# Order of field transposes, batch sums and PSUM evacuations on the tensor and scalar engines, and the pacing of the gathers

A Trainium2 kernel in raw Bass, reviewed for correctness before it was run.

## The reference

~~~python
import numpy as np
import jax
import jax.numpy as jnp
def _softmax(x, axis=-1):
    return jax.nn.softmax(x, axis=axis)
def _gelu(x):
    return jax.nn.gelu(x, approximate=True)
def _silu(x):
    return jax.nn.silu(x)
def _sigmoid(x):
    return jax.nn.sigmoid(x)
def _layernorm(x, axis=-1, eps=1e-05):
    m = jnp.mean(x, axis=axis, keepdims=True)
    v = jnp.var(x, axis=axis, keepdims=True)
    return (x - m) / jnp.sqrt(v + eps)
def _scatter_add(tgt, idx, src, axis=0):
    return tgt.at[idx].add(src)
def _segment_sum(src, seg, n):
    return jax.ops.segment_sum(src, seg, n)
kernel_name = 'mk_dlrm_tower_d1_rec_r8_ffe6a9'
def setup_inputs(seed: int=0):
    np.random.seed(seed)
    _w = jnp.asarray
    def _rec_inputs():
        import jax
        import jax.numpy as jnp
        _tk = jax.random.key(seed)
        dense_ctx = jax.random.normal(jax.random.fold_in(_tk, 190), (1024, 16), jnp.float32)
        ids = jnp.stack([jax.random.randint(jax.random.fold_in(_tk, 200 + f), (1024,), 0, v, jnp.int32) for f, v in enumerate([1250, 1250, 1000, 125000, 12500, 12500, 1250, 125000, 125000, 1000, 1000, 12500, 12500, 12500, 1000, 1000, 1000, 1000, 1250, 1000, 1000, 1250, 1250, 1000, 1000, 12500, 12500, 1000, 1250, 12500, 1000, 1250])], axis=1)
        tbl_0 = 0.05 * jax.random.normal(jax.random.fold_in(_tk, 500 + 0), (1250, 64), jnp.float32)
        tbl_1 = 0.05 * jax.random.normal(jax.random.fold_in(_tk, 500 + 1), (1250, 64), jnp.float32)
        tbl_2 = 0.05 * jax.random.normal(jax.random.fold_in(_tk, 500 + 2), (1000, 64), jnp.float32)
        tbl_3 = 0.05 * jax.random.normal(jax.random.fold_in(_tk, 500 + 3), (125000, 64), jnp.float32)
        tbl_4 = 0.05 * jax.random.normal(jax.random.fold_in(_tk, 500 + 4), (12500, 64), jnp.float32)
        tbl_5 = 0.05 * jax.random.normal(jax.random.fold_in(_tk, 500 + 5), (12500, 64), jnp.float32)
        tbl_6 = 0.05 * jax.random.normal(jax.random.fold_in(_tk, 500 + 6), (1250, 64), jnp.float32)
        tbl_7 = 0.05 * jax.random.normal(jax.random.fold_in(_tk, 500 + 7), (125000, 64), jnp.float32)
        tbl_8 = 0.05 * jax.random.normal(jax.random.fold_in(_tk, 500 + 8), (125000, 64), jnp.float32)
        tbl_9 = 0.05 * jax.random.normal(jax.random.fold_in(_tk, 500 + 9), (1000, 64), jnp.float32)
        tbl_10 = 0.05 * jax.random.normal(jax.random.fold_in(_tk, 500 + 10), (1000, 64), jnp.float32)
        tbl_11 = 0.05 * jax.random.normal(jax.random.fold_in(_tk, 500 + 11), (12500, 64), jnp.float32)
        tbl_12 = 0.05 * jax.random.normal(jax.random.fold_in(_tk, 500 + 12), (12500, 64), jnp.float32)
        tbl_13 = 0.05 * jax.random.normal(jax.random.fold_in(_tk, 500 + 13), (12500, 64), jnp.float32)
        tbl_14 = 0.05 * jax.random.normal(jax.random.fold_in(_tk, 500 + 14), (1000, 64), jnp.float32)
        tbl_15 = 0.05 * jax.random.normal(jax.random.fold_in(_tk, 500 + 15), (1000, 64), jnp.float32)
        tbl_16 = 0.05 * jax.random.normal(jax.random.fold_in(_tk, 500 + 16), (1000, 64), jnp.float32)
        tbl_17 = 0.05 * jax.random.normal(jax.random.fold_in(_tk, 500 + 17), (1000, 64), jnp.float32)
        tbl_18 = 0.05 * jax.random.normal(jax.random.fold_in(_tk, 500 + 18), (1250, 64), jnp.float32)
        tbl_19 = 0.05 * jax.random.normal(jax.random.fold_in(_tk, 500 + 19), (1000, 64), jnp.float32)
        tbl_20 = 0.05 * jax.random.normal(jax.random.fold_in(_tk, 500 + 20), (1000, 64), jnp.float32)
        tbl_21 = 0.05 * jax.random.normal(jax.random.fold_in(_tk, 500 + 21), (1250, 64), jnp.float32)
        tbl_22 = 0.05 * jax.random.normal(jax.random.fold_in(_tk, 500 + 22), (1250, 64), jnp.float32)
        tbl_23 = 0.05 * jax.random.normal(jax.random.fold_in(_tk, 500 + 23), (1000, 64), jnp.float32)
        tbl_24 = 0.05 * jax.random.normal(jax.random.fold_in(_tk, 500 + 24), (1000, 64), jnp.float32)
        tbl_25 = 0.05 * jax.random.normal(jax.random.fold_in(_tk, 500 + 25), (12500, 64), jnp.float32)
        tbl_26 = 0.05 * jax.random.normal(jax.random.fold_in(_tk, 500 + 26), (12500, 64), jnp.float32)
        tbl_27 = 0.05 * jax.random.normal(jax.random.fold_in(_tk, 500 + 27), (1000, 64), jnp.float32)
        tbl_28 = 0.05 * jax.random.normal(jax.random.fold_in(_tk, 500 + 28), (1250, 64), jnp.float32)
        tbl_29 = 0.05 * jax.random.normal(jax.random.fold_in(_tk, 500 + 29), (12500, 64), jnp.float32)
        tbl_30 = 0.05 * jax.random.normal(jax.random.fold_in(_tk, 500 + 30), (1000, 64), jnp.float32)
        tbl_31 = 0.05 * jax.random.normal(jax.random.fold_in(_tk, 500 + 31), (1250, 64), jnp.float32)
        _rk = jax.random.fold_in(_tk, 7)
        W_top1 = 0.0441942 * jax.random.normal(jax.random.fold_in(_tk, 801), (512, 512), jnp.float32)
        W_top2 = 0.0441942 * jax.random.normal(jax.random.fold_in(_tk, 802), (512, 256), jnp.float32)
        W_top3 = 0.0625 * jax.random.normal(jax.random.fold_in(_tk, 803), (256, 1), jnp.float32)
        b_top1 = jnp.zeros((512,), jnp.float32)
        b_top2 = jnp.zeros((256,), jnp.float32)
        return (dense_ctx, ids, tbl_0, tbl_1, tbl_2, tbl_3, tbl_4, tbl_5, tbl_6, tbl_7, tbl_8, tbl_9, tbl_10, tbl_11, tbl_12, tbl_13, tbl_14, tbl_15, tbl_16, tbl_17, tbl_18, tbl_19, tbl_20, tbl_21, tbl_22, tbl_23, tbl_24, tbl_25, tbl_26, tbl_27, tbl_28, tbl_29, tbl_30, tbl_31, W_top1, b_top1, W_top2, b_top2, W_top3)
    dense_ctx, ids, tbl_0, tbl_1, tbl_2, tbl_3, tbl_4, tbl_5, tbl_6, tbl_7, tbl_8, tbl_9, tbl_10, tbl_11, tbl_12, tbl_13, tbl_14, tbl_15, tbl_16, tbl_17, tbl_18, tbl_19, tbl_20, tbl_21, tbl_22, tbl_23, tbl_24, tbl_25, tbl_26, tbl_27, tbl_28, tbl_29, tbl_30, tbl_31, W_top1, b_top1, W_top2, b_top2, W_top3 = _rec_inputs()
    def _L0_rec_setup():
        import jax, jax.numpy as jnp
        import numpy as np
        BATCH = 256
        NUM_FIELDS = 32
        EMBED = 64
        NPAIRS = NUM_FIELDS * (NUM_FIELDS - 1) // 2
        ROW, COL = np.triu_indices(NUM_FIELDS, k=1)
        ROW = jnp.asarray(ROW)
        COL = jnp.asarray(COL)
        key = jax.random.key(seed)
        k1, k2 = jax.random.split(key)
        emb_inputs = jax.random.normal(k1, (BATCH, NUM_FIELDS, EMBED), dtype=jnp.float32)
        fan_in = NPAIRS * EMBED
        fan_out = EMBED * EMBED
        std = float(np.sqrt(2.0 / (fan_in + fan_out)))
        kernel = jax.random.normal(k2, (EMBED, NPAIRS, EMBED), dtype=jnp.float32) * std
        return {'emb_inputs': emb_inputs, 'kernel': kernel}
    _L0_rec_all = _L0_rec_setup()
    _L0_rec_in = {k: v for k, v in _L0_rec_all.items() if k in ('kernel',)}
    del _L0_rec_all
    return {'dense_ctx': dense_ctx, 'ids': ids, 'tbl_0': tbl_0, 'tbl_1': tbl_1, 'tbl_2': tbl_2, 'tbl_3': tbl_3, 'tbl_4': tbl_4, 'tbl_5': tbl_5, 'tbl_6': tbl_6, 'tbl_7': tbl_7, 'tbl_8': tbl_8, 'tbl_9': tbl_9, 'tbl_10': tbl_10, 'tbl_11': tbl_11, 'tbl_12': tbl_12, 'tbl_13': tbl_13, 'tbl_14': tbl_14, 'tbl_15': tbl_15, 'tbl_16': tbl_16, 'tbl_17': tbl_17, 'tbl_18': tbl_18, 'tbl_19': tbl_19, 'tbl_20': tbl_20, 'tbl_21': tbl_21, 'tbl_22': tbl_22, 'tbl_23': tbl_23, 'tbl_24': tbl_24, 'tbl_25': tbl_25, 'tbl_26': tbl_26, 'tbl_27': tbl_27, 'tbl_28': tbl_28, 'tbl_29': tbl_29, 'tbl_30': tbl_30, 'tbl_31': tbl_31, 'W_top1': W_top1, 'b_top1': b_top1, 'W_top2': W_top2, 'b_top2': b_top2, 'W_top3': W_top3, 'L0_rec_kernel': _L0_rec_in['kernel']}
def reference(dense_ctx, ids, tbl_0, tbl_1, tbl_2, tbl_3, tbl_4, tbl_5, tbl_6, tbl_7, tbl_8, tbl_9, tbl_10, tbl_11, tbl_12, tbl_13, tbl_14, tbl_15, tbl_16, tbl_17, tbl_18, tbl_19, tbl_20, tbl_21, tbl_22, tbl_23, tbl_24, tbl_25, tbl_26, tbl_27, tbl_28, tbl_29, tbl_30, tbl_31, W_top1, b_top1, W_top2, b_top2, W_top3, L0_rec_kernel):
    import jax
    import jax.numpy as jnp
    def _L0_rec_ref(emb_inputs, kernel):
        import jax, jax.numpy as jnp
        import numpy as np
        BATCH = 256
        NUM_FIELDS = 32
        EMBED = 64
        NPAIRS = NUM_FIELDS * (NUM_FIELDS - 1) // 2
        ROW, COL = np.triu_indices(NUM_FIELDS, k=1)
        ROW = jnp.asarray(ROW)
        COL = jnp.asarray(COL)
        p = emb_inputs[:, ROW]
        q = emb_inputs[:, COL]
        kp = jnp.einsum('bpj,ipj->bpi', p, kernel)
        outputs = jnp.sum(kp * q, axis=-1)
        return outputs[:, None, :]
    e = jnp.stack([tbl_0[ids[:, 0]], tbl_1[ids[:, 1]], tbl_2[ids[:, 2]], tbl_3[ids[:, 3]], tbl_4[ids[:, 4]], tbl_5[ids[:, 5]], tbl_6[ids[:, 6]], tbl_7[ids[:, 7]], tbl_8[ids[:, 8]], tbl_9[ids[:, 9]], tbl_10[ids[:, 10]], tbl_11[ids[:, 11]], tbl_12[ids[:, 12]], tbl_13[ids[:, 13]], tbl_14[ids[:, 14]], tbl_15[ids[:, 15]], tbl_16[ids[:, 16]], tbl_17[ids[:, 17]], tbl_18[ids[:, 18]], tbl_19[ids[:, 19]], tbl_20[ids[:, 20]], tbl_21[ids[:, 21]], tbl_22[ids[:, 22]], tbl_23[ids[:, 23]], tbl_24[ids[:, 24]], tbl_25[ids[:, 25]], tbl_26[ids[:, 26]], tbl_27[ids[:, 27]], tbl_28[ids[:, 28]], tbl_29[ids[:, 29]], tbl_30[ids[:, 30]], tbl_31[ids[:, 31]]], axis=1)
    z = _L0_rec_ref(e, L0_rec_kernel)
    z = z.reshape(z.shape[0], -1)
    h = jnp.concatenate([z, dense_ctx], axis=1)
    h = jnp.maximum(h @ W_top1 + b_top1, 0.0)
    h = jnp.maximum(h @ W_top2 + b_top2, 0.0)
    y = h @ W_top3
    return y
_drawn_inputs = setup_inputs
def setup_inputs(seed=0):
    import zlib
    import numpy as np
    out = dict(_drawn_inputs(seed))
    spreads = {'b_top1': (0.0, 0.1), 'b_top2': (0.0, 0.1)}
    factors = {'tbl_0': 8.0,
     'tbl_1': 8.0,
     'tbl_2': 8.0,
     'tbl_3': 8.0,
     'tbl_4': 8.0,
     'tbl_5': 8.0,
     'tbl_6': 8.0,
     'tbl_7': 8.0,
     'tbl_8': 8.0,
     'tbl_9': 8.0,
     'tbl_10': 8.0,
     'tbl_11': 8.0,
     'tbl_12': 8.0,
     'tbl_13': 8.0,
     'tbl_14': 8.0,
     'tbl_15': 8.0,
     'tbl_16': 8.0,
     'tbl_17': 8.0,
     'tbl_18': 8.0,
     'tbl_19': 8.0,
     'tbl_20': 8.0,
     'tbl_21': 8.0,
     'tbl_22': 8.0,
     'tbl_23': 8.0,
     'tbl_24': 8.0,
     'tbl_25': 8.0,
     'tbl_26': 8.0,
     'tbl_27': 8.0,
     'tbl_28': 8.0,
     'tbl_29': 8.0,
     'tbl_30': 8.0,
     'tbl_31': 8.0,
     'L0_rec_kernel': 8.0}
    for name, (base, spread) in spreads.items():
        noise = np.random.default_rng([zlib.crc32(name.encode()), seed]).standard_normal(out[name].shape)
        drawn = base * np.exp(spread * noise) if base else spread * noise
        out[name] = jnp.asarray(drawn.astype(out[name].dtype))
    for name, factor in factors.items():
        out[name] = (out[name] * factor).astype(out[name].dtype)
    return out
~~~

## The kernel before

This version passed the check below.

~~~python
import numpy as np
import concourse.bass as bass
import concourse.mybir as mybir
F32 = mybir.dt.float32
I32 = mybir.dt.int32
ALU = mybir.AluOpType
ACT = mybir.ActivationFunctionType
BATCH, FIELDS, EMBED, DENSE = 1024, 32, 64, 16
HID1, HID2 = 512, 256
P = 128
HALVES = 2
ROWS = BATCH // HALVES
BLOCKS = BATCH // P
GROUPS = FIELDS // 2
FOURS = FIELDS // 4
TILES = FIELDS * (FIELDS - 1) // 4
SLOTS = TILES // 2
FC = (2 * TILES + DENSE) // P
CHUNK_TILES = P // 2
N1, N2 = HID1 // P, HID2 // P
K_LOAD = 8
K_AHEAD = 3
KP_RING = 3
PROD_RING = 15
LAG = 7
RAW_RING = 4
WIDTH = 256
STAGES = (1, 2, 2, 2)
LAST = len(STAGES) - 1
STAGES_PER_HALF = ROWS // WIDTH
BATCH_UNITS = (8, 8)
FIRST_BATCH_UNITS = (4, 4, 4, 4)
MIX0_ODD, GROUP_AT, MIX0_EVEN, MIX1_AT, MIX1_RING = 0, 1, 2 * GROUPS + 1, 2 * GROUPS + 2, 4
PLACES = MIX1_AT + MIX1_RING
def mixed_fields(m, i):
    if m % 2 == 0:
        return (4 * m, 4 * m + 3) if i == 0 else (4 * m + 1, 4 * m + 3)
    return (4 * m + 2, 4 * m + 1) if i == 0 else (4 * m + 2, 4 * m)
def slot_order():
    order = []
    for k in range(2, GROUPS):
        for a in range(2 * (k // 2)):
            order.append(((2 * a, (k, None)), (2 * a + 1, (k, None))))
        if k >= 5 and (k % 4 == 1 or k == GROUPS - 1):
            m = 2 * ((k - 5) // 4) if k < GROUPS - 1 else FOURS - 2
            order.append(((4 * m, (2 * m + 1, None)), (4 * m + 1, (0, m))))
            order.append(((4 * m + 4, (0, m + 1)), (4 * m + 5, (2 * m + 3, None))))
            if m % 4 == 2:
                order.append(((4 * m - 6, (1, m - 2)), (4 * m - 1, (1, m - 1))))
                order.append(((4 * m + 2, (1, m)), (4 * m + 7, (1, m + 1))))
    return order
SLOT = slot_order()
assert len(SLOT) == SLOTS
assert all(a[0] % 2 == 0 and b[0] % 2 == 1 for a, b in SLOT)
def partners(tile):
    factor, m = tile[1]
    return (2 * factor, 2 * factor + 1) if m is None else mixed_fields(m, factor)
TILE = [tile for slot in SLOT for tile in slot]
assert len({frozenset((tile[0], f)) for tile in TILE for f in partners(tile)}) == 2 * TILES
def group_place(st, k):
    return GROUP_AT + GROUPS * (st % 2) + k
def mixed_place(i, m):
    if i == 0:
        return MIX0_ODD if m % 2 else MIX0_EVEN
    return MIX1_AT + m % MIX1_RING
def factor_place(st, tile):
    factor, m = tile[1]
    return group_place(st, factor) if m is None else mixed_place(factor, m)
def groups_of(tile):
    owner, (factor, m) = tile
    return [owner // 2, factor] if m is None else [owner // 2, 2 * m, 2 * m + 1]
LOOKUP = (0, 1, 2)
SMALL, SMALL_C = 1000, 8
HOT_PAUSE = 4
HOT_UNITS = 2 * SMALL_C * WIDTH // (2 * ROWS)
WARM = 9
HOT_FIRST, HOT_LAST_AT = 3, 0
SPILL_AT = (1, 3)
PACE = 6
DENSE_AT = 24
UNIT_SLOTS = ROWS // WIDTH
UNIT = [(st, s) for st in range(len(STAGES)) for s in range(0, SLOTS, UNIT_SLOTS)]
UNITS = len(UNIT)
CHUNK_UNITS = CHUNK_TILES // (2 * UNIT_SLOTS)
def unit_slots(u):
    return range(UNIT[u][1], UNIT[u][1] + UNIT_SLOTS)
def unit_at(st, s):
    return (st * SLOTS + s) // UNIT_SLOTS
def batches():
    out = []
    for st in range(len(STAGES)):
        for c in range(0, SLOTS // UNIT_SLOTS, CHUNK_UNITS):
            first, end = c, min(c + CHUNK_UNITS, SLOTS // UNIT_SLOTS)
            for n in BATCH_UNITS if c or st else FIRST_BATCH_UNITS:
                out.append((st, unit_at(st, 0) + first, min(n, end - first)))
                first += out[-1][2]
            assert first == end
    return out
BATCHES = batches()
BATCH_OF = [b for b, (st, u, n) in enumerate(BATCHES) for i in range(n)]
def batch_tiles(b):
    st, first, n = BATCHES[b]
    return [(2 * s + q, u, i, q) for u in range(first, first + n) for i, s in enumerate(unit_slots(u))
            for q in range(2)]
def summed_behind(b):
    st, first, n = BATCHES[b + 1]
    return first + min(LAG, n) - 1
def runs():
    out = [[]]
    for u in range(UNITS):
        out[-1].append(u)
        if BATCH_OF[u] and u == summed_behind(BATCH_OF[u] - 1):
            out.append([])
    return out
def one_factor(u):
    st = UNIT[u][0]
    return len({factor_place(st, tile) for x in unit_slots(u) for tile in SLOT[x]}) == 1
def spilled_units():
    return [run[i] for run in runs()[1:-1] for i in SPILL_AT if i + KP_RING < len(run)]
SPILLED = spilled_units()
DVE_ORDER = [u for run in runs() for u in [u for u in run if u not in SPILLED] + [u for u in run if u in SPILLED]]
DONE_AT = {u: i + 1 for i, u in enumerate(DVE_ORDER)}
def done_through(n):
    return max(DONE_AT[u] for u in range(n))
def chunk_end(st, c):
    t = min((c + 1) * CHUNK_TILES, TILES) - 1
    return BATCH_OF[unit_at(st, t // 2)]
def mix_unit(st, m):
    k = min(2 * m + 2, GROUPS - 1)
    return unit_at(st, next(s for s in range(SLOTS) if SLOT[s][0][1] == (k, None))) + 2
def mixed_free(st, m):
    places = [mixed_place(i, m) for i in range(2)]
    before = [u for u in range(mix_unit(st, m)) for s in unit_slots(u) for tile in SLOT[s]
              if tile[1][1] is not None and mixed_place(*tile[1]) in places]
    return done_through(max(before) + 1) if before else 0
def gather_order():
    gathers, events = [], []
    for st, n in enumerate(STAGES):
        for k in range(0, GROUPS, n):
            first = len(gathers)
            if st or k not in LOOKUP:
                gathers += [(g, st) for g in range(k, k + n)]
            events.append((st, k, n, range(first, len(gathers))))
    return gathers, events
GATHER, EVENT = gather_order()
EVENT_OF = [e for e, (st, k, n, raws) in enumerate(EVENT) for r in raws]
def lookup_of(e):
    st, k, n, raws = EVENT[e]
    return LOOKUP.index(k) if st == 0 and k in LOOKUP else None
def group_event(st, k):
    return next(e for e, (s, first, n, raws) in enumerate(EVENT) if s == st and first <= k < first + n)
TRANSPOSE_AT = [0, 0, 0, 1, 2, 4, 7, 10, 13, 16, 20, 22, 27, 30, 35, 38, 43, 50, 55, 62, 69, 77, 85, 93, 101, 109,
                117, 124, 131, 139, 147, 155, 163, 171, 179, 186, 193, 201, 209, 217]
assert len(TRANSPOSE_AT) == len(EVENT)
assert all(TRANSPOSE_AT[group_event(UNIT[u][0], g)] <= u
           for u in range(UNITS) for s in unit_slots(u) for tile in SLOT[s] for g in groups_of(tile))
def gather_unit(r):
    if r < RAW_RING:
        return 0
    e = EVENT_OF[r - RAW_RING]
    st, k, n, raws = EVENT[e]
    return TRANSPOSE_AT[e] + PACE if n == 2 and r - RAW_RING == raws[1] else 0
def events_at(u):
    return [e for e in range(len(EVENT)) if TRANSPOSE_AT[e] == u]
def fours_at(u):
    return [m for m in range(FOURS) if mix_unit(UNIT[u][0], m) == u]
def feature_place(t, n):
    c, i = divmod(t, CHUNK_TILES)
    return c, 32 * (i % 4) + 2 * (i // 4) + n
def dense_row(n):
    used = 2 * (TILES - (FC - 1) * CHUNK_TILES) // 4
    return 32 * (n // (32 - used)) + used + n % (32 - used)
def pairwise_tower(nc, dense, ids, hot_ids, row_no, small, tables, kd, ident_in, sel_in, w1, b1, w2, b2, w3, out):
    from contextlib import ExitStack
    ctx = ExitStack()
    with ctx:
        def sb(name, shape, dt=F32):
            return ctx.enter_context(nc.sbuf_tensor(name, shape, dt))
        def sem(name):
            return ctx.enter_context(nc.semaphore(name))
        ids_sb = sb("ids_sb", [P, BLOCKS, FIELDS], I32)
        raw = sb("raw", [P, RAW_RING, 2, 2, EMBED])
        pair = sb("pair", [P, PLACES, WIDTH])
        k_sb = sb("k_sb", [P, SLOTS, P])
        prod = sb("prod", [P, PROD_RING, 2, ROWS])
        z_sb = sb("z_sb", [P, FC, BATCH])
        w3_sb = sb("w3_sb", [P, N2, 32])
        hot_ids_sb = sb("hot_ids_sb", [P, len(LOOKUP), 2 * WIDTH], I32)
        row_sb = sb("row_sb", [P, SMALL_C])
        b1_sb = sb("b1_sb", [P, N1])
        b2_sb = sb("b2_sb", [P, N2])
        ident = sb("ident", [P, P])
        ones_sel = sb("ones_sel", [P, 64])
        T_SLOTS = len(LOOKUP) * 2 * SMALL_C * EMBED // P
        table_sb = k_sb[:, SLOTS - T_SLOTS:SLOTS, :].rearrange("p a n -> p (a n)").rearrange(
            "p (i n c e) -> p i n c e", i=len(LOOKUP), n=2, c=SMALL_C)
        def hot(i, c):
            return prod[:, HOT_UNITS * i + c // 2, c % 2, :]
        W_SLOTS = (FC * HID1 + N1 * HID2) // P
        w1_sb = k_sb[:, 0:FC * N1, :].rearrange("p (c a) n -> p c (a n)", c=FC)
        w2_sb = k_sb[:, FC * N1:W_SLOTS, :].rearrange("p (c a) n -> p c (a n)", c=N1)
        h1_sb = prod[:, 0:4, :, :].rearrange("p (h a) b n -> p h (a b) n", h=HALVES)
        h2_sb = prod[:, 4:6, :, :]
        y_sb = prod[:, 6, 0, :]
        kp = [ctx.enter_context(nc.psum_tensor(f"kp{i}", [P, 2, ROWS], F32)) for i in range(KP_RING)]
        z_ps = ctx.enter_context(nc.psum_tensor("z_ps", [P, WIDTH], F32))
        tr_ps = ctx.enter_context(nc.psum_tensor("tr_ps", [P, ROWS], F32))
        K_LOADS = [(0, K_LOAD // 2), (K_LOAD // 2, K_LOAD)]
        K_LOADS += [(j, min(j + K_LOAD, SLOTS)) for j in range(K_LOAD, SLOTS, K_LOAD)]
        K_LOAD_AT = {first: j for j, (first, end) in enumerate(K_LOADS)}
        ids_in = sem("ids_in")
        ids_rest_in = sem("ids_rest_in")
        zeros_ready = sem("zeros_ready")
        consts_in = sem("consts_in")
        row_no_in = sem("row_no_in")
        hot_ids_in = [sem(f"hot_ids_in{i}") for i in range(len(LOOKUP))]
        table_in = [sem(f"table_in{i}") for i in range(len(LOOKUP))]
        table_rest_in = [sem(f"table_rest_in{i}") for i in range(len(LOOKUP))]
        hot_ready = sem("hot_ready")
        raw_in = [sem(f"raw_in{i}") for i in range(RAW_RING)]
        k_in = [sem(f"k_in{j}") for j in range(len(K_LOADS))]
        weights_in = sem("weights_in")
        dense_in = sem("dense_in")
        transposed = sem("transposed")
        evacuated = sem("evacuated")
        mixed_copied = sem("mixed_copied")
        mixed_in = [sem(f"mixed_in{i}") for i in range(MIX1_RING)]
        kp_done = sem("kp_done")
        prod_done = sem("prod_done")
        spilled = sem("spilled")
        reduced = sem("reduced")
        z_out = sem("z_out")
        z_last = sem("z_last")
        mlp_done = sem("mlp_done")
        mlp_out = sem("mlp_out")
        y_stored = sem("y_stored")
        def event_ps(e):
            return z_ps if e == 1 else tr_ps
        MLP = [(1, h, n) for h in range(HALVES) for n in range(N1)]
        MLP += [(2, h, n) for h in range(HALVES) for n in range(N2)] + [(3, 0, 0)]
        def mlp_at(layer, h, n):
            return MLP.index((layer, h, n))
        def mixed_use(st, m):
            return st * (FOURS // MIX1_RING) + m // MIX1_RING
        block = ctx.enter_context(nc.Block())
        @block.sync
        def _(sp):
            def load_k(j):
                first, end = K_LOADS[j]
                sp.dma_start(k_sb[:, first:end, :], kd[:, first:end, :]).then_inc(k_in[j], 16)
            def mix_across(st, m):
                sp.wait_ge(evacuated, group_event(st, 2 * m) + 1)
                if mixed_free(st, m):
                    sp.wait_ge(prod_done, mixed_free(st, m))
                low, high = slice(0, 64), slice(64, 128)
                to, of = (low, high) if m % 2 == 0 else (high, low)
                sp.dma_start(pair[to, mixed_place(1, m), :], pair[of, group_place(st, 2 * m), :]).then_inc(mixed_in[m % MIX1_RING], 16)
            def load_hot_ids(i):
                sp.dma_start(hot_ids_sb[:, i, :],
                             hot_ids[i:i + 1, :].broadcast_to([P, 2 * WIDTH])).then_inc(hot_ids_in[i], 16)
            def load_tables(i):
                half = SMALL_C // 2
                sp.dma_start(table_sb[:, i, :, 0:half, :], small[:, i, :, 0:half, :]).then_inc(table_in[i], 16)
                sp.dma_start(table_sb[:, i, :, half:, :], small[:, i, :, half:, :]).then_inc(table_rest_in[i], 16)
            load_hot_ids(0)
            sp.dma_start(row_sb[:, :], row_no).then_inc(row_no_in, 16)
            load_tables(0)
            for i in range(1, len(LOOKUP)):
                load_hot_ids(i)
                load_tables(i)
            load_k(0)
            for i in range(len(LOOKUP)):
                sp.wait_ge(table_in[i], 16)
                sp.wait_ge(table_rest_in[i], 16)
            for j in range(1, K_AHEAD):
                load_k(j)
            for u in range(UNITS):
                st, s = UNIT[u]
                for m in fours_at(u):
                    mix_across(st, m)
                if u == DENSE_AT:
                    sp.wait_ge(kp_done, u + 1)
                    sp.dma_start(z_sb[:, FC - 1, :], dense).then_inc(dense_in, 16)
                if st == 0 and s in K_LOAD_AT and K_LOAD_AT[s] + K_AHEAD < len(K_LOADS):
                    sp.wait_ge(kp_done, u + 1)
                    load_k(K_LOAD_AT[s] + K_AHEAD)
                if st == LAST and s == W_SLOTS:
                    sp.wait_ge(kp_done, u)
                    sp.dma_start(w1_sb, w1).then_inc(weights_in, 16)
                    sp.dma_start(w2_sb, w2).then_inc(weights_in, 16)
                    sp.dma_start(w3_sb[:, :, :], w3).then_inc(weights_in, 16)
                    sp.dma_start(b1_sb[:, :], b1).then_inc(weights_in, 16)
                    sp.dma_start(b2_sb[:, :], b2).then_inc(weights_in, 16)
        @block.gpsimd
        def _(pool):
            nc.gpsimd.memset(z_sb[:, 0, 0:WIDTH], 0.0).then_inc(zeros_ready, 1)
            pool.wait_ge(ids_in, 16)
            for r, (g, b) in enumerate(GATHER):
                if b and not GATHER[r - 1][1]:
                    pool.wait_ge(ids_rest_in, 16)
                if r >= RAW_RING and EVENT_OF[r - RAW_RING] != (EVENT_OF[r - RAW_RING - 1] if r > RAW_RING else None):
                    pool.wait_ge(transposed, EVENT_OF[r - RAW_RING] + 1)
                if gather_unit(r):
                    pool.wait_ge(kp_done, gather_unit(r))
                for i in range(2):
                    for n in range(2):
                        f = 2 * g + n
                        nc.gpsimd.indirect_dma_start(
                            raw[:, r % RAW_RING, i, n, :], None, tables[f],
                            bass.IndirectOffsetOnAxis(ap=ids_sb[:, 2 * b + i, f:f + 1], axis=0),
                        ).then_inc(raw_in[r % RAW_RING], 16)
        @block.scalar
        def _(act):
            act.dma_start(ids_sb[:, 0:WIDTH // P, :], ids[:, 0:WIDTH // P, :]).then_inc(ids_in, 16)
            act.dma_start(ident[:, :], ident_in).then_inc(consts_in, 16)
            act.dma_start(ones_sel[:, :], sel_in).then_inc(consts_in, 16)
            act.dma_start(ids_sb[:, WIDTH // P:, :], ids[:, WIDTH // P:, :]).then_inc(ids_rest_in, 16)
            def evacuate(e):
                st, k, n, raws = EVENT[e]
                if st >= 2 and k == 0:
                    act.wait_ge(prod_done, done_through(unit_at(st - 1, 0)))
                act.wait_ge(transposed, e + 1)
                nc.scalar.activation(pair[:, group_place(st, k):group_place(st, k) + n, :],
                                     event_ps(e)[:, 0:n * WIDTH].rearrange("p (n w) -> p n w", n=n),
                                     ACT.Copy).then_inc(evacuated, 1)
            def mix_copies(st, m):
                act.wait_ge(evacuated, group_event(st, 2 * m + 1) + 1)
                if mixed_free(st, m):
                    act.wait_ge(prod_done, mixed_free(st, m))
                a, b = mixed_place(0, m), mixed_place(1, m)
                k = group_place(st, 2 * m)
                one, both = (slice(0, 64), slice(64, 128)) if m % 2 == 0 else (slice(64, 128), slice(0, 64))
                nc.scalar.activation(pair[one, a, :], pair[one, k, :], ACT.Copy).then_inc(mixed_copied, 1)
                nc.scalar.activation(pair[both, a:b + 1:b - a, :],
                                     pair[both, k + 1:k + 2, :].broadcast_to([64, 2, WIDTH]),
                                     ACT.Copy).then_inc(mixed_copied, 1)
            def spill(u):
                act.wait_ge(reduced, BATCH_OF[u - PROD_RING] + 1)
                act.wait_ge(kp_done, u + 1)
                nc.scalar.activation(prod[:, u % PROD_RING, :, :], kp[u % KP_RING][:, :, :],
                                     ACT.Copy).then_inc(spilled, 1)
            def features_out(st, c):
                act.wait_ge(reduced, chunk_end(st, c) + 1)
                nc.scalar.activation(z_sb[:, c, st * WIDTH:(st + 1) * WIDTH], z_ps[:, :], ACT.Copy).then_inc(z_out, 1)
            for u in range(UNITS):
                st, s = UNIT[u]
                for c in range(FC - 1):
                    if u == summed_behind(chunk_end(st, c)) + 1:
                        features_out(st, c)
                for e in events_at(u):
                    evacuate(e)
                for m in fours_at(u):
                    mix_copies(st, m)
                if u in SPILLED:
                    spill(u)
            act.wait_ge(weights_in, 5 * 16)
            for i in range(len(MLP)):
                layer, h, n = MLP[i]
                src = kp[(UNITS + i) % KP_RING]
                act.wait_ge(mlp_done, i + 1)
                if i == 0:
                    act.wait_ge(reduced, len(BATCHES))
                if layer == 1:
                    nc.scalar.activation(h1_sb[:, h, n, :], src[:, 0, :], ACT.Relu,
                                         bias=b1_sb[:, n:n + 1]).then_inc(mlp_out, 1)
                elif layer == 2:
                    nc.scalar.activation(h2_sb[:, h, n, :], src[:, 0, :], ACT.Relu,
                                         bias=b2_sb[:, n:n + 1]).then_inc(mlp_out, 1)
                else:
                    nc.scalar.activation(y_sb[0:64, :], src[0:64, 0, :], ACT.Copy).then_inc(mlp_out, 1)
            act.wait_ge(mlp_out, len(MLP))
            act.dma_start(out, y_sb[0:64:32, :]).then_inc(y_stored, 16)
            act.wait_ge(y_stored, 16)
        @block.vector
        def _(dve):
            def add_dense(st):
                dve.wait_ge(reduced, chunk_end(st, FC - 1) + 1)
                dve.wait_ge(dense_in, 16)
                last = z_sb[:, FC - 1, st * WIDTH:(st + 1) * WIDTH]
                nc.vector.tensor_tensor(last, z_ps[:, :], last, ALU.add).then_inc(z_last, 1)
            def wait_factors(st, tiles):
                for owner, (k, m) in tiles:
                    if m is None:
                        dve.wait_ge(evacuated, group_event(st, k) + 1)
                    else:
                        dve.wait_ge(mixed_copied, 2 * (st * FOURS + m + 1))
                        if k == 1:
                            dve.wait_ge(mixed_in[m % MIX1_RING], 16 * (mixed_use(st, m) + 1))
            def make_hot(i):
                dve.wait_ge(hot_ids_in[i], 16)
                for c in range(SMALL_C):
                    if (i or c) and c % HOT_PAUSE == 0:
                        dve.wait_ge(hot_ready, SMALL_C * i + c)
                    nc.vector.tensor_scalar(hot(i, c), hot_ids_sb[:, i, :], row_sb[:, c:c + 1], None,
                                            ALU.is_equal).then_inc(hot_ready, 1)
            dve.wait_ge(row_no_in, 16)
            for i in range(HOT_FIRST):
                make_hot(i)
            summed = 0
            for u in DVE_ORDER:
                st, s = UNIT[u]
                if u < HOT_UNITS * len(LOOKUP) and u % HOT_UNITS == 0:
                    dve.wait_ge(transposed, group_event(0, LOOKUP[u // HOT_UNITS]) + 1)
                if st and u == summed_behind(chunk_end(st - 1, FC - 1)) + 1:
                    add_dense(st - 1)
                if u >= PROD_RING and BATCH_OF[u - PROD_RING] >= summed:
                    summed = BATCH_OF[u - PROD_RING] + 1
                    dve.wait_ge(reduced, summed)
                tiles = [tile for x in unit_slots(u) for tile in SLOT[x]]
                if u in SPILLED:
                    dve.wait_ge(spilled, SPILLED.index(u) + 1)
                    columns = prod[:, u % PROD_RING, :, :]
                else:
                    dve.wait_ge(kp_done, u + 1)
                    columns = kp[u % KP_RING]
                if len({factor_place(st, tile) for tile in tiles}) == 1:
                    wait_factors(st, tiles[:1])
                    place = factor_place(st, tiles[0])
                    nc.vector.tensor_tensor(
                        prod[:, u % PROD_RING, :, :].rearrange("p q (i n) -> p (q i) n", i=UNIT_SLOTS),
                        columns[:, :, :].rearrange("p q (i n) -> p (q i) n", i=UNIT_SLOTS),
                        pair[:, place:place + 1, :].broadcast_to([P, 2 * UNIT_SLOTS, WIDTH]),
                        ALU.mult).then_inc(prod_done, 1)
                else:
                    wait_factors(st, tiles)
                    for i in range(UNIT_SLOTS):
                        a, b = [factor_place(st, tile) for tile in tiles[2 * i:2 * i + 2]]
                        last = nc.vector.tensor_tensor(prod[:, u % PROD_RING, :, i * WIDTH:(i + 1) * WIDTH],
                                                       columns[:, :, i * WIDTH:(i + 1) * WIDTH],
                                                       pair[:, a:b + 1:b - a, :], ALU.mult)
                    last.then_inc(prod_done, 1)
                if HOT_FIRST < len(LOOKUP) and u == HOT_LAST_AT:
                    make_hot(HOT_FIRST)
            add_dense(LAST)
        @block.tensor
        def _(pe):
            pe.wait_ge(zeros_ready, 1)
            for i in range(WARM):
                nc.tensor.matmul(kp[KP_RING - 1][:, 1, 0:WIDTH], z_sb[:, 0, 0:P], z_sb[:, 0, 0:WIDTH],
                                 start=True, stop=True)
            def transpose_event(e):
                st, k, n, raws = EVENT[e]
                if e > 1:
                    pe.wait_ge(evacuated, e if e > 2 else 1)
                lookup = lookup_of(e)
                if lookup is not None:
                    pe.wait_ge(table_in[lookup], 16)
                    for c in range(SMALL_C):
                        if c == SMALL_C // 2:
                            pe.wait_ge(table_rest_in[lookup], 16)
                        pe.wait_ge(hot_ready, SMALL_C * lookup + c + 1)
                        for i in range(2):
                            last = nc.tensor.matmul(event_ps(e)[64 * i:64 * i + 64, 0:WIDTH], table_sb[:, lookup, i, c, :],
                                                    hot(lookup, c)[:, i * WIDTH:(i + 1) * WIDTH],
                                                    start=(c == 0), stop=(c == SMALL_C - 1), skip_group_check=True)
                for r in raws:
                    if r == 0:
                        pe.wait_ge(consts_in, 2 * 16)
                    g, b = GATHER[r]
                    pe.wait_ge(raw_in[r % RAW_RING], (r // RAW_RING + 1) * 4 * 16)
                    for i in range(2):
                        to = (g - k) * WIDTH + i * P
                        last = nc.tensor.transpose(event_ps(e)[:, to:to + P],
                                                   raw[:, r % RAW_RING, i, :, :].rearrange("p a n -> p (a n)"),
                                                   ident[:, :])
                last.then_inc(transposed, 1)
            def products(u):
                st, s = UNIT[u]
                if u - KP_RING in SPILLED:
                    pe.wait_ge(spilled, SPILLED.index(u - KP_RING) + 1)
                elif u >= KP_RING:
                    pe.wait_ge(prod_done, DONE_AT[u - KP_RING])
                for i, x in enumerate(unit_slots(u)):
                    if st == 0 and x in K_LOAD_AT:
                        pe.wait_ge(k_in[K_LOAD_AT[x]], 16)
                    for q in range(2):
                        owner = SLOT[x][q][0]
                        rows = slice(64 * q, 64 * q + 64)
                        pe.wait_ge(evacuated, group_event(st, owner // 2) + 1)
                        last = nc.tensor.matmul(kp[u % KP_RING][:, q, i * WIDTH:(i + 1) * WIDTH], k_sb[rows, x, :],
                                                pair[rows, group_place(st, owner // 2), :],
                                                start=True, stop=True)
                last.then_inc(kp_done, 1)
            def reductions(b):
                st, first, n = BATCHES[b]
                tiles = batch_tiles(b)
                c = tiles[0][0] // CHUNK_TILES
                if tiles[0][0] == 0 and st:
                    pe.wait_ge(z_last, st)
                elif tiles[0][0] and tiles[0][0] % CHUNK_TILES == 0:
                    pe.wait_ge(z_out, st * (FC - 1) + c)
                pe.wait_ge(prod_done, done_through(first + n))
                for t, u, i, q in tiles:
                    g = t % 4
                    col = 2 * ((t % CHUNK_TILES) // 4)
                    last = nc.tensor.matmul(z_ps[32 * g:32 * g + 32, :], ones_sel[:, 30 - col:62 - col],
                                            prod[:, u % PROD_RING, q, i * WIDTH:(i + 1) * WIDTH],
                                            start=(t % CHUNK_TILES < 4),
                                            stop=(t % CHUNK_TILES >= CHUNK_TILES - 4 or t >= TILES - 4),
                                            skip_group_check=True)
                last.then_inc(reduced, 1)
            def mlp_step(i):
                layer, h, n = MLP[i]
                after = (h + 1) * STAGES_PER_HALF
                if i < KP_RING:
                    pe.wait_ge(prod_done, DONE_AT[UNITS + i - KP_RING])
                else:
                    pe.wait_ge(mlp_out, i - KP_RING + 1)
                dst = kp[(UNITS + i) % KP_RING]
                if layer == 1:
                    for c in range(FC):
                        if c < FC - 1:
                            pe.wait_ge(z_out, (after - 1) * (FC - 1) + c + 1)
                        else:
                            pe.wait_ge(z_last, after)
                        last = nc.tensor.matmul(dst[:, 0, :], w1_sb[:, c, n * P:(n + 1) * P],
                                                z_sb[:, c, h * ROWS:(h + 1) * ROWS],
                                                start=(c == 0), stop=(c == FC - 1))
                elif layer == 2:
                    for c in range(N1):
                        pe.wait_ge(mlp_out, mlp_at(1, h, c) + 1)
                        last = nc.tensor.matmul(dst[:, 0, :], w2_sb[:, c, n * P:(n + 1) * P], h1_sb[:, h, c, :],
                                                start=(c == 0), stop=(c == N1 - 1))
                else:
                    for c in range(N2):
                        for half in range(HALVES):
                            pe.wait_ge(mlp_out, mlp_at(2, half, c) + 1)
                            last = nc.tensor.matmul(dst[32 * half:32 * half + 32, 0, :], w3_sb[:, c, :],
                                                    h2_sb[:, half, c, :], start=(c == 0), stop=(c == N2 - 1),
                                                    skip_group_check=True)
                last.then_inc(mlp_done, 1)
            for u in range(UNITS):
                for e in events_at(u):
                    transpose_event(e)
                products(u)
                b = BATCH_OF[u]
                if b and u == summed_behind(b - 1):
                    reductions(b - 1)
            pe.wait_ge(weights_in, 5 * 16)
            mlp_step(0)
            reductions(len(BATCHES) - 1)
            for i in range(1, len(MLP)):
                mlp_step(i)
def kernel(**inputs):
    import numpy as _np
    import concourse.bacc as _bacc
    from concourse import mybir as _mybir
    from concourse.bass_utils import run_bass_kernel_spmd as _run
    tables = [_np.asarray(inputs[f"tbl_{f}"]) for f in range(FIELDS)]
    small = [f for f in range(FIELDS) if tables[f].shape[0] == SMALL][:2 * len(LOOKUP)]
    others = [f for f in range(FIELDS) if f not in small]
    field_at = [small.pop(0) if i // 2 in LOOKUP else others.pop(0) for i in range(FIELDS)]
    tables = [tables[f] for f in field_at]
    small = _np.zeros((2 * len(LOOKUP), P * SMALL_C, EMBED), _np.float32)
    for i in range(len(LOOKUP)):
        for n in range(2):
            small[2 * i + n, 0:SMALL] = tables[2 * LOOKUP[i] + n]
    small = small.reshape(len(LOOKUP), 2, P, SMALL_C, EMBED).transpose(2, 0, 1, 3, 4)
    pair_no = {}
    for r in range(FIELDS):
        for c in range(r + 1, FIELDS):
            pair_no[(r, c)] = len(pair_no)
    pairs = len(pair_no)
    kin = _np.asarray(inputs["L0_rec_kernel"])
    k_order = _np.zeros((SLOTS, 2, 2), _np.int64)
    w1_rows = _np.zeros((FC, P), _np.int64)
    for s in range(SLOTS):
        for q in range(2):
            owner = SLOT[s][q][0]
            for n, partner in enumerate(partners(SLOT[s][q])):
                first, second = field_at[owner], field_at[partner]
                p = pair_no[(min(first, second), max(first, second))]
                k_order[s, owner % 2, n] = p if first < second else pairs + p
                w1_rows[feature_place(2 * s + q, n)] = p
    dense = _np.asarray(inputs["dense_ctx"])
    dense_rows = _np.zeros((P, BATCH), dense.dtype)
    for n in range(DENSE):
        w1_rows[FC - 1, dense_row(n)] = pairs + n
        dense_rows[dense_row(n)] = dense[:, n]
    kt = _np.concatenate([kin.transpose(2, 1, 0), kin], axis=1)
    kt = kt[:, k_order.reshape(-1), :].reshape(EMBED, SLOTS, 2, 2, EMBED)
    kd = kt.transpose(2, 0, 1, 3, 4).reshape(P, SLOTS, P)
    w1 = _np.asarray(inputs["W_top1"])[w1_rows.reshape(-1)].reshape(FC, P, HID1).transpose(1, 0, 2)
    w2 = _np.asarray(inputs["W_top2"]).reshape(N1, P, HID2).transpose(1, 0, 2)
    w3 = _np.zeros((P, N2, 32), _np.float32)
    w3[:, :, 0] = _np.asarray(inputs["W_top3"]).reshape(N2, P).transpose(1, 0)
    b1 = _np.asarray(inputs["b_top1"]).reshape(N1, P).transpose(1, 0)
    b2 = _np.asarray(inputs["b_top2"]).reshape(N2, P).transpose(1, 0)
    ids_in = _np.asarray(inputs["ids"])[:, field_at]
    ids = ids_in.reshape(BLOCKS, P, FIELDS).transpose(1, 0, 2)
    hot_ids = _np.stack([ids_in[0:WIDTH, 2 * k:2 * k + 2].transpose(1, 0).reshape(-1) for k in LOOKUP])
    row_no = _np.arange(P * SMALL_C, dtype=_np.float32).reshape(P, SMALL_C)
    sel = _np.zeros((P, 64), _np.float32)
    sel[0:64, 30] = 1.0
    sel[64:128, 31] = 1.0
    arrays = {"dense": dense_rows, "ids": ids, "hot_ids": hot_ids, "row_no": row_no, "small": small, "ident": _np.eye(P, dtype=_np.float32), "sel": sel}
    for f in range(FIELDS):
        arrays[f"tbl_{f}"] = tables[f]
    arrays.update(kd=kd, w1=w1, b1=b1, w2=w2, b2=b2, w3=w3)
    nc = _bacc.Bacc("TRN2", target_bir_lowering=False, num_devices=1)
    feed, ap = {}, {}
    for name, a in arrays.items():
        a = _np.ascontiguousarray(a)
        feed[f"in_{name}"] = a
        ap[name] = nc.dram_tensor(f"in_{name}", a.shape, _mybir.dt.from_np(a.dtype), kind="ExternalInput").ap()
    out = nc.dram_tensor("out_y", (HALVES, ROWS), _mybir.dt.float32, kind="ExternalOutput").ap()
    pairwise_tower(nc, ap["dense"], ap["ids"], ap["hot_ids"], ap["row_no"], ap["small"], [ap[f"tbl_{f}"] for f in range(FIELDS)], ap["kd"],
                   ap["ident"], ap["sel"], ap["w1"], ap["b1"], ap["w2"], ap["b2"], ap["w3"], out)
    r = _run(nc, [feed], core_ids=[0])
    return r.results[0]["out_y"].reshape(BATCH, 1)
~~~

## The change

When a group transpose falls due right after a batch of feature sums, the tensor engine now issues the transpose first, and the scalar engine evacuates it before copying a finished chunk of features. Evacuation then overlaps the long run of reduction matmuls, so new field vectors reach `pair` sooner. A helper `sums_before(u)` picks those units. `PACE` drops from 6 to 2 so that the second gather of each later event starts earlier.

~~~diff
--- before.py
+++ after.py
@@ -75,9 +75,9 @@
 HOT_UNITS = 2 * SMALL_C * WIDTH // (2 * ROWS)
 WARM = 9
 HOT_FIRST, HOT_LAST_AT = 3, 0
 SPILL_AT = (1, 3)
-PACE = 6
+PACE = 2
 DENSE_AT = 24
 UNIT_SLOTS = ROWS // WIDTH
 UNIT = [(st, s) for st in range(len(STAGES)) for s in range(0, SLOTS, UNIT_SLOTS)]
 UNITS = len(UNIT)
@@ -104,8 +104,10 @@
             for q in range(2)]
 def summed_behind(b):
     st, first, n = BATCHES[b + 1]
     return first + min(LAG, n) - 1
+def sums_before(u):
+    return u > 0 and BATCH_OF[u - 1] > 0 and u - 1 == summed_behind(BATCH_OF[u - 1] - 1)
 def runs():
     out = [[]]
     for u in range(UNITS):
         out[-1].append(u)
@@ -343,13 +345,13 @@
                 act.wait_ge(reduced, chunk_end(st, c) + 1)
                 nc.scalar.activation(z_sb[:, c, st * WIDTH:(st + 1) * WIDTH], z_ps[:, :], ACT.Copy).then_inc(z_out, 1)
             for u in range(UNITS):
                 st, s = UNIT[u]
+                for e in events_at(u):
+                    evacuate(e)
                 for c in range(FC - 1):
                     if u == summed_behind(chunk_end(st, c)) + 1:
                         features_out(st, c)
-                for e in events_at(u):
-                    evacuate(e)
                 for m in fours_at(u):
                     mix_copies(st, m)
                 if u in SPILLED:
                     spill(u)
@@ -529,14 +531,16 @@
                                                     h2_sb[:, half, c, :], start=(c == 0), stop=(c == N2 - 1),
                                                     skip_group_check=True)
                 last.then_inc(mlp_done, 1)
             for u in range(UNITS):
-                for e in events_at(u):
-                    transpose_event(e)
+                if not sums_before(u):
+                    for e in events_at(u):
+                        transpose_event(e)
                 products(u)
-                b = BATCH_OF[u]
-                if b and u == summed_behind(b - 1):
-                    reductions(b - 1)
+                if sums_before(u + 1):
+                    for e in events_at(u + 1):
+                        transpose_event(e)
+                    reductions(BATCH_OF[u] - 1)
             pe.wait_ge(weights_in, 5 * 16)
             mlp_step(0)
             reductions(len(BATCHES) - 1)
             for i in range(1, len(MLP)):
~~~

## The check

The check is the build for the chip, then a run in the instruction-level simulator with its race detector on. The run must end, and the outputs must be finite and agree with the reference within bounds. The ways it can end:

A. it passes
B. a data race: two accesses to the same memory (SBUF, PSUM or DRAM) that nothing orders, a PSUM bank conflict among them
C. a semaphore race: a wait that different increments can meet, or an increment or clear that is not ordered with a wait and can change what the wait sees
D. deadlock or hang: instructions wait on each other for ever, whether the build finds the cycle, the simulator stops, or the run times out
E. NaN or inf turns up in an output or on the way
F. wrong values: finite, but they differ from the reference by more than the check allows
G. a read of memory that was never written or still holds another tile's data, or an access out of bounds
H. the build refuses the kernel: no space, an operand or instruction that the hardware rules do not allow, or a check of the builder such as low-precision accumulation
I. the chip stops the program with an error

## The review, before the run

**Schedule in numbers.** There are 62 units per stage and 248 in all. Batches hold 4, 4, 4, 4, then 8, with 6 at each stage's end. `reductions` follow units 7, 11, 15, 22, 30, 38, 46, 54, 61, 68, 76, … 240, 247. Of `TRANSPOSE_AT`, event 9 (unit 16) and events 18 to 39 (55, 62, 69, … 217) come directly after such a unit, so exactly these move. The others still run under `if not sums_before(u)`. Each event is issued once and in rising order. At `u = 247`, `events_at(248)` is empty and `reductions(32)` still runs.

**Deadlock, the place that deserves the least trust.** The tensor engine now waits inside `transpose_event(e)` before it issues `reductions(b)`. The scalar engine waits for `transposed` before `features_out`, which waits for `reduced`.
- At unit 55 the tensor engine runs products(54), event 18, reductions(7). The scalar engine runs evacuate(18), then `features_out(0, 2)` with `reduced >= 8`. The two orders agree.
- The coincidences of event and `features_out` are units 55, 85, 101, 117, 147, 163, 179 and 209. All are `sums_before` units, so the transpose is hoisted at each one. Units 23, 39, 225 and 241 have no event.
- Event e needs `evacuated >= e`, which means evacuate(e-1) at an earlier unit. Scalar work before it needs only sums issued before the current one. For example, spills 63 and 65 need `reduced >= 9`, which comes after unit 61.
- `mix_copies` may wait for a whole run of `DVE_ORDER`. The products of that run precede the hoisted transpose, and its ring slots need only sums of earlier runs.
- `evacuate(24)` and `evacuate(32)` wait for `prod_done` 62 and 124, at units 101 and 163. The three-deep `kp` ring has already forced those.

**Gathers.** `PACE` only changes a `kp_done` threshold. Reuse of `raw` is held by `pool.wait_ge(transposed, EVENT_OF[r - RAW_RING] + 1)`, and the second raw of an event inherits that wait. Event 18's second gather waits for `kp_done >= 45`, and its transpose follows product 54, so no cycle arises. Each `raw_in` slot gains 64 per use, and its next user starts only after the transpose that consumed it. The peak of gathers in flight stays at the opening four ring slots.

**tr_ps.** `pe.wait_ge(evacuated, e if e > 2 else 1)` still orders each overwrite after the previous read.

**z_ps.** The first batch of a later chunk waits for `z_out`, and the first of a later stage for `z_last`. Neither relied on `evacuated` implying that `features_out` had finished. `features_out` and `add_dense` wait for `reduced` explicitly.

**PSUM banks.** Evacuation of `tr_ps` now overlaps writes to `z_ps`. The earlier version already left evacuate(13) unordered against reductions(4). It also ran transposes in the middle of a `z_ps` accumulation: event 14 at unit 35 lies between the sums after 30 and 38. The Trainium skill's PSUM page says that clearing written-bits covers a whole bank, so a shared bank would already have spoiled those sums. The two tensors are therefore in separate banks.

**prod.** `spill` and the vector engine both wait for `reduced` of the unit 15 earlier. No ordering came only from transposes following sums.

**pair.** Stage st overwrites the places of stage st-2 after `prod_done` covers that stage. Vector-engine waits on `mixed_copied` and `mixed_in` extend this to the copies and to the DMA across partitions.

**kp.** Products wait for `spilled` or `DONE_AT[u - KP_RING]`, unchanged.

**Semaphores.** `transposed`, `evacuated`, `reduced` and `z_out` each have one incrementing engine. Their own order is unchanged, so every count still names the same event.

**Shapes, numerics, uninitialised reads.** Operands, start flags and the order of accumulation within `z_ps` are the same. The MLP's waits are untouched.

Chances: A 93%, B 2%, C 0.5%, D 2.5%, E 0.3%, F 0.7%, G 0.5%, H 0.4%, I 0.1%.

Forecast: A

## The result

The version passed the check. It also gave the right result on a Trainium2 chip.

## An earlier try

An earlier version of this change deadlocked:

~~~text
DeadlockException: Deadlock detected!
simulate(): machine quiescent with 17 timeline(s) still parked — deadlock:
  core 0 I-1416: parked on SemWait { wait: SyncWait { sync_type: semaphore, id: 148, ant_name: Some("reduced"), wait_mode: sem_ge_imm, wait_value: Some(34), wait_reg: None }, receive_overhead_ns: 8 }
  core 0 I-1418: parked on DeviceAcquire { device: Engine { engine: Activation, component: WAIT_STAGE }, role: OTHER, parts: DeviceParts { mask: 65535, mode: 0 } }
  core 0 I-1420: parked on DeviceAcquire { device: Engine { engine: Activation, component: WAIT_STAGE }, role: OTHER, parts: DeviceParts { mask: 65535, mode: 0 } }
  core 0 I-1422: parked on DeviceAcquire { device: Engine { engine: Activation, component: WAIT_STAGE }, role: OTHER, parts: DeviceParts { mask: 65535, mode: 0 } }
  core 0 I-1424: parked on DeviceAcquire { device: Engine { engine: Activation, component: WAIT_STAGE }, role: OTHER, parts: DeviceParts { mask: 65535, mode: 0 } }
  core 0 I-1426: parked on DeviceAcquire { device: Engine { engine: Activation, component: WAIT_STAGE }, role: OTHER, parts: DeviceParts { mask: 65535, mode: 0 } }
[cut]
~~~

From that version to this one:

~~~diff
--- before.py
+++ after.py
@@ -106,7 +106,7 @@
     st, first, n = BATCHES[b + 1]
     return first + min(LAG, n) - 1
 def sums_before(u):
-    return u < UNITS and u > 0 and BATCH_OF[u - 1] > 0 and u - 1 == summed_behind(BATCH_OF[u - 1] - 1)
+    return u > 0 and BATCH_OF[u - 1] > 0 and u - 1 == summed_behind(BATCH_OF[u - 1] - 1)
 def runs():
     out = [[]]
     for u in range(UNITS):
~~~

## Which parts matter

Each of these was run through the same check:

- the change without its part at lines 79 to 79 (from `PACE = 6`) of the kernel before: passed the check
- the change without its part at lines 347 to 347 (from `for c in range(FC - 1):`) of the kernel before: deadlocked ("DeadlockException: Deadlock detected! / simulate(): machine quiescent with 9 timeline(s) still parked — deadlock: /   core 0 I-1002: parked on SemWait { wait: SyncWait { sync_type: semaphore, id: 139, ant_name: Some("evacuated"), wait_mode: sem_ge_imm, wait_value: Some(2), wait_reg: None }, receive_overhead_ns: 8 }")

## Why

**The last trip of the tensor loop.** Stage 0 has 10 batches and each of the other three has 8, so `len(BATCHES)` is 34. Batch 33 is summed after the loop by `reductions(len(BATCHES) - 1)`. Batch 32 must be summed inside it: batch 33 starts at unit 242 and holds 6 units, so `summed_behind(32)` is 242 + 6 - 1 = 247, the last unit. There the loop asks `sums_before(248)`. `BATCH_OF[247]` is a valid index, the answer is true, and `events_at(248)` is empty because `TRANSPOSE_AT` ends at 217. `reductions(32)` runs, and `reduced` reaches 34.

**The earlier try decides this point.** Its only difference was `u < UNITS and` at the front of the helper. `sums_before(248)` was then false, so `reductions(32)` was dropped.
- In code order the tensor engine went on to `mlp_step(0)`, `reductions(33)`, two more MLP steps, and then step 3, which waits for `mlp_out`.
- In code order the scalar engine passes `mlp_done` for step 0, reaches `act.wait_ge(reduced, len(BATCHES))`, and only then would raise `mlp_out`.
- `reduced` stopped at 33. The scalar engine therefore waits for an increment that no code issues, and the tensor engine waits for the scalar engine. The tool's "reduced" with `wait_value: Some(34)` fits that wait: the parked lines printed right after it name the Activation engine, and no other scalar wait needs 34. The vector engine's `add_dense(LAST)` waits for 34 too and could not have ended either.

**The calls on the scalar engine.** The change has an insertion of the `evacuate` loop at line 347 and a separate deletion at lines 350 and 351. The run labelled 347 to 347 fits leaving out the insertion alone, so that `evacuate` is never called.
- In code order the scalar engine's first wait on `evacuated` is then `mix_copies(0, 0)` at unit 2, for `group_event(0, 1) + 1` = 2, the printed value.
- The tensor engine would stop earlier, at event 2 in unit 0, which waits for 1.
- Only `evacuate` raises `evacuated`, so both wait for a missing increment.

That run shows that the calls are needed. It does not test the old order of `features_out` and `evacuate` beside the new tensor order (not run). By count that mix looks free of a cycle: at unit 55, `transpose_event(18)` needs only 18 evacuations, all due by unit 50, and `reductions(7)` then follows with no wait on event 18.

**The order as written.** The tensor engine runs products(54), event 18, `reductions(7)`. The scalar engine runs evacuate(18), then `features_out(0, 2)`, which waits for `reduced` of 8. Every moved event is issued once: `if not sums_before(u)` skips it at the top of the trip after the one that hoisted it. Without that guard an event would be issued twice and `transposed` would run ahead of its event numbers (not run).

**`tr_ps`.** `pe.wait_ge(evacuated, e if e > 2 else 1)` keeps a later transpose from overwriting the tile before it is read.

**`raw`.** Reuse is ordered by `pool.wait_ge(transposed, EVENT_OF[r - RAW_RING] + 1)`. `PACE` only adds a `kp_done` threshold: event 18's second gather waits for 43 + 2 = 45 products, and 55 precede its transpose. The run that kept `PACE = 6` passed. A `PACE` of 13 would ask for 56 and should hang (not run).

**Not settled.** No run isolates the tensor engine's part. No timing is shown, so the gain is unknown. The code does not show in which banks `z_ps` and `tr_ps` are placed; the passing runs support separate ones.

## On a chip

The version gave the right result on a Trainium2 chip, but no time is shown, so nothing says whether the new order or the smaller `PACE` is faster. The Trainium skill's PSUM page says that reads colliding in one bank can return wrong data, near the edge of the overlap even without an error; scalar reads of `tr_ps` can overlap tensor writes of `z_ps`, and a right result is support rather than proof that they never share a bank.

## The review in hindsight

The review was right, and the step that decided it is "At `u = 247`, `events_at(248)` is empty and `reductions(32)` still runs." It evaluated the new condition one past the last unit, where the earlier try lost a batch and hung.

Its list of the units that carry sums, and of the events directly after them (unit 16, then 55 to 217), also checks out against `BATCHES` and `TRANSPOSE_AT`. That list, with the guard `if not sums_before(u)`, is what supports "Each event is issued once and in rising order." The figure of 45 for event 18's second gather is correct too.

The claim that `tr_ps` and `z_ps` lie in separate banks was inferred from the earlier version's pass rather than read from an allocation line. It was presented as an inference, and the result does not contradict it. One slip does no harm: "Event e needs `evacuated >= e`" does not hold for events 1 and 2 (event 2 waits for 1, met within unit 0), and neither of them moved.

## What to carry to other kernels

When a loop's trailing action is rewritten as a look-ahead test on the next index, evaluate the test at the last trip and count the increments against the final wait. Here a bound of `u < UNITS` dropped one batch of 34, and a wait for 34 never ended. When calls that raise a semaphore are moved, check that each is still issued exactly once: a run in which the `evacuated` increments appear to be missing altogether stopped on a wait for 2.
